# A change to a kernel

A Trainium2 kernel in Tile for eight cores. Each change is traced through the code before it is run; then its result is given, and at the end why.

## The inputs

From the reference program:

~~~python
kernel_name = 'mk_hybrid_d1_jaxref_r8_36182b'
~~~

The reference program's inputs, by name, type and shape, before any split over the cores:

~~~text
L0_attn_a_x: bfloat16 [2, 2048, 128]
L0_attn_a_Wq: bfloat16 [128, 128]
L0_attn_a_bq: bfloat16 [128]
L0_attn_a_Wk: bfloat16 [128, 128]
L0_attn_a_bk: bfloat16 [128]
L0_attn_a_Wv: bfloat16 [128, 128]
L0_attn_a_bv: bfloat16 [128]
L0_attn_a_Wo: bfloat16 [128, 128]
L0_attn_a_bo: bfloat16 [128]
L0_attn_b_W_up: bfloat16 [128, 128]
L0_attn_b_W_v: bfloat16 [128, 128]
L0_attn_b_W_proj: bfloat16 [128, 128]
L0_attn_b_identity: bfloat16 [128]
L0_attn_b_W_scan_raw: bfloat16 [128, 128]
L0_ffn_Wg: bfloat16 [128, 16]
L0_ffn_w1: bfloat16 [16, 128, 512]
L0_ffn_w2: bfloat16 [16, 512, 128]
~~~

## The kernel

This version passes the check below. Parts that the changes do not touch are left out, as marked.

~~~python
import numpy as np
import concourse.bass as bass
import concourse.tile as tile
from concourse import mybir
F32 = mybir.dt.float32
F16 = mybir.dt.float16
BF16 = mybir.dt.bfloat16
ALU = mybir.AluOpType
ACTF = mybir.ActivationFunctionType
AX = mybir.AxisListType
P = 128
CAP = 80
NE = 16
NS = NE * CAP
SAFE = 70.0
SEED = 1
GROUP = [list(range(8))]
PAD = 64
H = 64
def input_shard_spec():
    return {"L0_attn_a_x": ("core_a", None, None)}
def _polar_coeffs(l, n):
    out, u = [], 1.0
    for _ in range(n):
        if l / u >= 1 - 5e-6:
            c = ((15 / 8) / u, (-10 / 8) / u**3, (3 / 8) / u**5)
        else:
            q, r = (3 * l + u) / 4, (l + 3 * u) / 4
            for _ in range(100):
                A = np.array([[l, l**3, l**5, 1], [q, q**3, q**5, -1], [r, r**3, r**5, 1], [u, u**3, u**5, -1]])
# ... lines 31 to 38 left out
def kernel(tc, ins, outs):
    K(tc, ins, outs).run()
class Order:
    LAT = {("DVE", "DVE"): 0.127, ("DVE", "PE"): 0.149, ("DVE", "ACT"): 0.128, ("DVE", "POOL"): 0.155,
# ... lines 43 to 45 left out
    MODE = 0.1085
    def __init__(self):
        self.ops, self.stream, self.kind = [], 0, 0
    def add(self, eng, dur, fn, deps, lock=None, unlock=None, mode=None, load=0.0, bank=None):
        self.ops.append((eng, dur, fn, sorted(set(deps)), lock, unlock, (self.stream, self.kind), mode, load, bank))
        self.kind += 1
        return len(self.ops) - 1
    def plan(self, users, holds, prio, look):
        ops, n, LAT = self.ops, len(self.ops), self.LAT
        left = [len(o[3]) for o in ops]
        ready, avail = {i for i in range(n) if not left[i]}, [0.0] * n
        free, held, lock_free, order, last, now, uses = {}, {}, {}, [], 0.0, None, {}
        while ready:
# ... lines 59 to 93 left out
            for u in users[i]:
# ... lines 95 to 98 left out
                if not left[u]:
                    ready.add(u)
        assert len(order) == n
        return last, order
    def emit(self, order):
        ops, n = self.ops, len(self.ops)
        if order is None:
            users, holds, tail = [[] for _ in ops], {}, [o[1] for o in ops]
# ... lines 107 to 130 left out
class K:
    def __init__(self, tc, ins, outs):
        self.tc, self.nc, self.out = tc, tc.nc, outs[0]
        self.safe, self.order = False, None
        self.i = {k.replace("L0_", ""): v for k, v in ins.items()}
    def const(self, arr, name, dt, eng=None):
        nc = self.nc
        t = self.cp.tile(list(arr.shape), dt, name=name)
        np_dt = {F32: np.float32, F16: np.float16, BF16: mybir.dt.np(BF16) if hasattr(mybir.dt, "np") else None}[dt]
        if dt == BF16:
            import ml_dtypes
            np_dt = ml_dtypes.bfloat16
        d = nc.inline_tensor(np.ascontiguousarray(arr.astype(np_dt)), name="c_" + name)
        (eng or nc.sync).dma_start(out=t[:], in_=d[:])
        return t
    def core_const(self, arr, name, dt, idx):
        import ml_dtypes
        nc = self.nc
        t = self.cp.tile(list(arr.shape[1:]), dt, name=name)
        np_dt = {F32: np.float32, F16: np.float16, BF16: ml_dtypes.bfloat16}[dt]
        a2 = np.ascontiguousarray(arr.astype(np_dt).reshape(arr.shape[0], P, -1))
        d = nc.inline_tensor(a2, name="c_" + name)
        o = t[:]
        if len(t.shape) > 2:
            o = o.rearrange({3: "p a b -> p (a b)", 4: "p a b c -> p (a b c)"}[len(t.shape)])
        nc.sync.dma_start(out=o.unsqueeze(1) if False else o, in_=d[bass.ds(idx, 1), :, :].rearrange("o p f -> p (o f)"))
        return t
    def run(self):
# ... lines 159 to 161 left out
        self.j = pid % 4
        with tc.sbuf_pool(name="const", bufs=1) as self.cp, tc.sbuf_pool(name="persist", bufs=1) as self.pp:
            with tc.manual_schedule(engines={mybir.EngineType.SP, mybir.EngineType.PE}):
                self.setup()
# ... lines 166 to 178 left out
    def setup(self):
        nc, tc, i = self.nc, self.tc, self.i
        cp, pp = self.cp, self.pp
        xb = i["attn_a_x"]
        self.epsc = pp.tile([P, 1], F32, name="epsc")
        nc.vector.memset(self.epsc[:], 1e-5)
        self.xo = pp.tile([P, 4, P], BF16, name="xo")
        self.xall = pp.tile([P, 16, P], BF16, name="xall")
        self.wnat = pp.tile([P, 8, P], BF16, name="wnat")
        self.bqk = pp.tile([P, 2], BF16, name="bqk")
        self.bvo = pp.tile([P, 2, P], BF16, name="bvo")
# ... lines 190 to 194 left out
        nc.scalar.dma_start(out=self.wnat[:, 0, :], in_=i[names[0]][:, :])
        nc.sync.dma_start(out=self.xo[:].unsqueeze(2), in_=xv[:, :, bass.ds(self.j, 1), :])
        nc.scalar.dma_start(out=self.xall[:, 0:1, :], in_=xr[:, 0:1, :])
        self.idh = self.const(eye, "idh", F16)
# ... lines 199 to 210 left out
        nc.sync.dma_start(out=self.wnat[:, 7, :], in_=i[names[7]][:, :])
        self.idf = self.const(eye, "idf", F32)
        for q in range(1, 4):
            nc.sync.dma_start(out=self.xall[:, 4 * q:4 * q + 4, :], in_=xr[:, 4 * q:4 * q + 4, :])
# ... lines 215 to 219 left out
        self.st = [pp.tile([P, 4, PAD + P], F16, name="st%d" % k) for k in range(10)]
        self.at = [pp.tile([H, 4, 32], F16, name="at%d" % k) for k in range(2)]
        self.zeros = pp.tile([P, 512], F16, name="zeros")
        self.onec = pp.tile([P, 1], F16, name="onec")
        self.abad = pp.tile([P, 1], F16, name="abad")
        self.cnt = pp.tile([1, 3], mybir.dt.int32, name="cnt")
        self.wgc = pp.tile([P, NE], F32, name="wgc")
        self.boc = pp.tile([P, 1], F32, name="boc")
        self.bob = pp.tile([P, 1], BF16, name="bob")
        nc.sync.dma_start(out=self.bob[:], in_=i["attn_a_bo"][:].rearrange("(p o) -> p o", o=1))
        self.xT = pp.tile([P, 512], F32, name="xT")
        self.x1 = pp.tile([P, 4, P], F32, name="x1")
        self.x2 = pp.tile([P, 4, P], F32, name="x2")
        self.x3 = pp.tile([P, 4, P], F32, name="x3")
        self.x4 = pp.tile([P, 4, P], BF16, name="x4")
    def setup_late(self):
        nc, tc, i = self.nc, self.tc, self.i
        cp, pp = self.cp, self.pp
        wgb = self.wgb = pp.tile([P, NE], BF16, name="wgb")
        nc.sync.dma_start(out=wgb[:], in_=i["ffn_Wg"][:, :])
        self.wg = pp.tile([P, NE], F32, name="wg")
# ... lines 241 to 243 left out
        L = np.triu(np.ones((P, P)), 1)
# ... lines 245 to 279 left out
        def shift(s):
            G, H = np.zeros((P, P)), np.zeros((P, P))
            for gg_ in range(4):
                for dd in range(32):
                    src = gg_ - s
                    if src >= 0:
                        G[32 * src + dd, 32 * gg_ + dd] = 1
                    else:
                        H[32 * (src + 4) + dd, 32 * gg_ + dd] = 1
            return G, H
        self.sh = self.const(np.stack(shift(1) + shift(2), 1), "sh", F16)
        G, H = shift(1)
# ... lines 292 to 299 left out
        idn = self.idn = pp.tile([P, 4], BF16, name="idn")
        for gg_ in range(4):
            nc.sync.dma_start(out=idn[32 * gg_:32 * gg_ + 32, :], in_=i["attn_b_identity"][:].rearrange("(l d) -> d l", d=32))
        self.ident = pp.tile([P, 4], F16, name="ident")
        self.w1 = pp.tile([P, NE, 512], BF16, name="w1")
        self.w2 = pp.tile([P, NE, 4, P], BF16, name="w2")
# ... lines 306 to 308 left out
    def late_casts(self):
        nc = self.nc
        nc.vector.tensor_copy(out=self.wg[:], in_=self.wgb[:])
        nc.vector.tensor_copy(out=self.ident[:], in_=self.idn[:])
        nc.vector.tensor_copy(out=self.boc[:], in_=self.bob[:])
        nc.gpsimd.memset(self.zeros[:], 0.0)
        nc.gpsimd.memset(self.onec[:], 1.0)
        nc.gpsimd.memset(self.abad[:], 0.0)
        for s in self.st:
            nc.gpsimd.tensor_copy(out=s[:, :, 0:PAD], in_=self.ident[:].unsqueeze(2).to_broadcast([P, 4, PAD]))
        for a in self.at:
            nc.gpsimd.memset(a[:], 0.0)
    def ln(self, pool, x, n, tag, outs):
        nc = self.nc
        st = pool.tile([P, n, 6], F32, name="st_" + tag)
        mv = pool.tile([P, n, 2], F32, name="mv_" + tag)
        rs = pool.tile([P, n], F32, name="rs_" + tag)
        for k in range(n):
            nc.vector.bn_stats(out=st[:, k, :], in_=x[:, k, :])
        for k in range(n):
            nc.vector.bn_aggr(out=mv[:, k, :], in_=st[:, k, :])
        nc.scalar.activation(rs[:], mv[:, :, 1], ACTF.Ln, bias=self.epsc[:])
        nc.scalar.activation(rs[:], rs[:], ACTF.Exp, scale=-0.5)
        for k in range(n):
            for o in outs:
                nc.vector.tensor_scalar(o[:, k, :], x[:, k, :], mv[:, k, 0:1], rs[:, k:k + 1], ALU.subtract, ALU.mult)
    def attention(self):
        nc, tc = self.nc, self.tc
        with tc.sbuf_pool(name="att", bufs=1) as ap, tc.sbuf_pool(name="attp", bufs=6) as ppool:
            self._attention(ap, ppool)
    def _attention(self, ap, ppool):
        nc, tc, pp = self.nc, self.tc, self.pp
        xno = ap.tile([P, 4, P], F16, name="xno")
        xn = ap.tile([P, 16, P], F16, name="xn")
        wT = pp.tile([P, 8, P], BF16, name="wT")
        xnT = ap.tile([P, 16, P], F16, name="xnT")
        xnoT = ap.tile([P, 4, P], F16, name="xnoT")
        kT = ap.tile([P, 2048], F16, name="kT")
        qT = ap.tile([P, 512], F16, name="qT")
        qx = ap.tile([P, 8, 512], F16, name="qx")
        va = ap.tile([P, 16, 16, 10], BF16, name="va")
        att = ap.tile([P, 4, P], F16, name="att")
        attT = ap.tile([P, 4, P], F16, name="attT")
        bqs = ap.tile([P, 2], F32, name="bqs")
        xb = ap.tile([P, 4, P], F32, name="xbo")
        xbT = ap.tile([P, 512], F32, name="xbT")
        self.wT = wT
        nc.gpsimd.memset(va[:, :, :, 8:9], 1.0)
        nc.vector.tensor_copy(out=bqs[:], in_=self.bqk[:])
        with tc.psum_pool(name="psx", bufs=1) as pS, tc.psum_pool(name="psm", bufs=2) as pM:
            po = [pS.tile([P, 512], F32, name="po%d" % b) for b in range(2)]
            for b in range(2):
                nc.vector.memset(po[b][:], 0.0)
            psv = [pS.tile([P, 2, 512], F32, name="S%d" % b) for b in range(2)]
            def wtrans(n, eng):
                ps = pM.tile([P, 512], BF16, name="ptw", tag="m")
                nc.tensor.transpose(ps[:, 0:P], self.wnat[:, n, :], self.idb[:])
                eng(out=wT[:, n, :], in_=ps[:, 0:P])
            act_copy = lambda out, in_: nc.scalar.copy(out, in_)
            wtrans(0, act_copy)
            wtrans(1, act_copy)
            self.ln(ap, self.xo, 4, "xo", [xno])
            ps = pM.tile([P, 512], F16, name="pto", tag="m")
            for g in range(4):
                nc.tensor.transpose(ps[:, g * P:(g + 1) * P], xno[:, g, :], self.idh[:])
            nc.scalar.copy(xnoT[:].rearrange("p g t -> p (g t)"), ps[:])
            nc.vector.tensor_scalar(bqs[:, 0:1], self.bqk[:, 0:1], float(8 ** -0.5), None, ALU.mult)
            nc.vector.tensor_copy(out=bqs[:, 1:2], in_=self.bqk[:, 1:2])
            pq = pM.tile([P, 512], F32, name="pq", tag="m")
            nc.tensor.matmul(pq[:], wT[:, 0, :], xnoT[:].rearrange("p g t -> p (g t)"), start=True, stop=True)
            nc.scalar.activation(qT[:], pq[:], ACTF.Identity, bias=bqs[:, 0:1], scale=float(8 ** -0.5))
            wtrans(2, act_copy)
            def chunk_ln(k0, k1):
                self.ln(ap, self.xall[:, k0:k1, :], k1 - k0, "xa%d" % k0, [xn[:, k0:k1, :]])
            def chunk_pe(k0, k1):
                ps = pM.tile([P, 512], F16, name="pta", tag="m")
                for k in range(k0, k1):
                    nc.tensor.transpose(ps[:, (k - k0) * P:(k - k0 + 1) * P], xn[:, k, :], self.idh[:])
                o, i_ = xnT[:, k0:k1, :].rearrange("p g t -> p (g t)"), ps[:, 0:(k1 - k0) * P]
                if k0 == 0:
                    nc.scalar.copy(o, i_)
                else:
                    nc.vector.tensor_copy(out=o, in_=i_)
            def chunk_kv(k0, k1):
                n = k1 - k0
                pk = pM.tile([P, 512], F32, name="pk", tag="m")
                nc.tensor.matmul(pk[:, 0:n * P], wT[:, 1, :], xnT[:, k0:k1, :].rearrange("p g t -> p (g t)"), start=True, stop=True)
                if k0 == 0:
                    nc.scalar.activation(kT[:, k0 * P:k1 * P], pk[:, 0:n * P], ACTF.Identity, bias=bqs[:, 1:2])
                else:
                    nc.vector.tensor_scalar(kT[:, k0 * P:k1 * P], pk[:, 0:n * P], bqs[:, 1:2], None, ALU.add)
                pv = pM.tile([P, 4, P], F32, name="pv", tag="m")
                for k in range(n):
                    nc.tensor.matmul(pv[:, k, :], xnT[:, k0 + k, :], wT[:, 2, :], start=True, stop=True)
                nc.vector.tensor_tensor(va[:, k0:k1, :, 0:8], pv[:, 0:n].rearrange("p k (h d) -> p k h d", d=8),
                                        self.bvo[:, 0, :].rearrange("p (h d) -> p h d", d=8).unsqueeze(1).to_broadcast([P, n, 16, 8]), ALU.add)
            chunk_ln(0, 1)
            chunk_pe(0, 1)
            qmask = lambda s: nc.vector.tensor_scalar(qx[:, s, :], qT[:], self.hmask[:, s:s + 1], None, ALU.mult)
            for s in range(2):
                qmask(s)
            chunk_kv(0, 1)
            for s in range(2, 4):
                qmask(s)
            chunk_ln(1, 4)
            self.setup_late()
            steps = []
            for us in ((0, 1), (2,), (3,)):
                for kb in range(16):
                    for u in us:
                        for ss in ([[2 * u], [2 * u + 1]] if kb < 8 else [[2 * u, 2 * u + 1]]):
                            steps.append((u, kb, ss))
            ns = len(steps)
            pts = {}
            def emit_S(i):
                u, kb, ss = steps[i]
                S, n = psv[i % 2], P - 8 * kb
                for si, s in enumerate(ss):
                    for b in range(2):
                        rhs = qx[64 * b:64 * b + 64, s, :].rearrange("p (g t) -> p g t", g=4)[:, :, 8 * kb:]
                        nc.tensor.matmul(S[:, b, 4 * n * si:4 * n * (si + 1)].rearrange("p (g t) -> p g t", g=4),
                                         kT[64 * b:64 * b + 64, kb * P:(kb + 1) * P], rhs, start=True, stop=True,
                                         tile_position=(64 * b, 0))
            def emit_exp(i):
                u, kb, ss = steps[i]
                S, n, nh = psv[i % 2], P - 8 * kb, 2 * len(ss)
                pt = ppool.tile([P, 1024], BF16, name="pt", tag="pt")
                ptv = pt[:, 0:nh * 4 * n]
                nc.scalar.activation(ptv.rearrange("p (b f) -> p b f", b=2), S[:, :, 0:4 * n * len(ss)], ACTF.Exp)
                band = ptv.rearrange("p (h g t) -> p h g t", h=nh, g=4)[:, :, :, 0:8]
                nc.vector.tensor_tensor(band, band, self.mask[:].unsqueeze(1).to_broadcast([P, nh, 4, 8]), ALU.mult)
                v = ptv.rearrange("p (h g t) -> p h g t", h=nh, g=4)
                for b in range(2):
                    for si, s in enumerate(ss):
                        pts.setdefault((u, kb), {})[2 * b + s - 2 * u] = v[:, b * len(ss) + si]
            def emit_PV(u, kb, heads):
                for c in (0, 2, 1, 3) if len(heads) < 4 else range(4):
                    if c not in heads:
                        continue
                    nc.tensor.matmul(po[u % 2][32 * c:32 * c + 9, :].rearrange("p (g t) -> p g t", g=4)[:, :, 8 * kb:],
                                     va[:, kb, 8 * (c // 2) + 2 * u + c % 2, 0:9], heads[c],
                                     start=(kb == 0), stop=(kb == 15), tile_position=(0, 32 * c), skip_group_check=True)
            def norm(u):
                raw = ppool.tile([P, 512], F32, name="raw", tag="raw", bufs=2)
                nc.vector.tensor_copy(out=raw[:], in_=po[u % 2][:])
                yield 1.0
                pb = pM.tile([P, 512], F32, name="pb", tag="m")
                for g in range(4):
                    nc.tensor.transpose(pb[:, g * P:(g + 1) * P], raw[:, g * P:(g + 1) * P], self.idf[:])
                pbv = pb[:].rearrange("p (g c d) -> p g c d", g=4, c=4)
                rc = ppool.tile([P, 4, 4], F32, name="rc", tag="rc", bufs=2)
                nc.vector.reciprocal(rc[:], pbv[:, :, :, 8])
                for b in range(2):
                    nc.vector.tensor_tensor(att[:, :, 64 * b + 16 * u:64 * b + 16 * u + 16].rearrange("p g (i d) -> p g i d", i=2),
                                            pbv[:, :, 2 * b:2 * b + 2, 0:8],
                                            rc[:, :, 2 * b:2 * b + 2].unsqueeze(3).to_broadcast([P, 4, 2, 8]), ALU.mult)
                yield
            def side():
                cks = ((1, 4), (4, 8), (8, 12), (12, 16))
                for q, ck in enumerate(cks):
                    chunk_pe(*ck)
                    yield (0.5 if q == 0 else 1.0)
                    chunk_kv(*ck)
                    if q < 3:
                        chunk_ln(*cks[q + 1])
                    yield (2.0 if q == 0 else 5.0)
                self.late_casts()
                for s in range(4, 8):
                    qmask(s)
                for n in (3, 4, 5, 6):
                    wtrans(n, nc.vector.tensor_copy)
                    yield 3.0
                yield 1.0
                ones = ap.tile([P, P], F32, name="wones")
                nc.gpsimd.memset(ones[:], -1.0 / P)
                yield 1.0
                ps = pM.tile([P, 512], F32, name="pwg", tag="m")
                nc.tensor.matmul(ps[:, 0:NE], ones[:], self.wg[:], start=True, stop=True)
                nc.vector.tensor_tensor(self.wgc[:], self.wg[:], ps[:, 0:NE], ALU.add)
                yield 2.0
                ps = pM.tile([P, 512], BF16, name="pxo", tag="m")
                for g in range(4):
                    nc.tensor.transpose(ps[:, g * P:(g + 1) * P], self.xo[:, g, :], self.idb[:])
                nc.vector.tensor_scalar(xbT[:], ps[:], self.boc[:], None, ALU.add)
                nc.gpsimd.tensor_tensor(xb[:], self.xo[:], self.bvo[:, 1, :].unsqueeze(1).to_broadcast([P, 4, P]), ALU.add)
                yield 2.0
                nrm = ap.tile([16, 6], F32, name="nrm")
                for k in range(5):
                    sq = ppool.tile([P, 512], BF16, name="sq", tag="sq", bufs=2)
                    a = qT[:] if k == 4 else kT[:, 512 * k:512 * k + 512]
                    nc.gpsimd.tensor_tensor(sq[:], a, a, ALU.mult)
                    yield 2.0
                    ps = pM.tile([P, 512], F32, name="pnr", tag="m")
                    nc.tensor.matmul(ps[0:16, :], self.hsum[:], sq[:], start=True, stop=True)
                    nc.vector.tensor_reduce(nrm[:, k:k + 1], ps[0:16, :], AX.X, ALU.max)
                    yield 2.0
                nc.vector.tensor_reduce(nrm[:, 5:6], nrm[:, 0:4], AX.X, ALU.max)
                nc.vector.tensor_scalar(nrm[:, 5:6], nrm[:, 5:6], nrm[:, 4:5], SAFE * SAFE, ALU.mult, ALU.is_lt)
                nc.vector.tensor_scalar(self.abad[0:16, :], nrm[:, 5:6], -1000.0, 1000.0, ALU.mult, ALU.add)
                yield
            gens, now = [[0.0, side()], [4.0, self.polar(ap, pM)]], 0.0
            emit_S(0)
            emit_S(1)
            ready = []
            def flush():
                while ready:
                    u, kb = ready.pop(0)
                    emit_PV(u, kb, pts.pop((u, kb)))
                    if kb == 15:
                        gens.append([now, norm(u)])
            for i in range(ns):
                emit_exp(i)
                if i + 2 < ns:
                    emit_S(i + 2)
                flush()
                u, kb, ss = steps[i]
                if len(pts[(u, kb)]) == 4:
                    ready.append((u, kb))
                now += 0.05 + len(ss) * 8 * (P - 8 * kb) * 0.00084
                for gen in list(gens):
                    if gen[0] <= now:
                        d = next(gen[1], self)
                        if d is self:
                            gens.remove(gen)
                        else:
                            gen[0] = max(gen[0] + (d or 1.6), now)
            flush()
            for gen in gens:
                for _ in gen[1]:
                    pass
            ps = pM.tile([P, 512], F16, name="pat", tag="m")
            for g in range(4):
                nc.tensor.transpose(ps[:, g * P:(g + 1) * P], att[:, g, :], self.idh[:])
            nc.scalar.copy(attT[:].rearrange("p g t -> p (g t)"), ps[:])
            pt = pM.tile([P, 512], F32, name="pxT", tag="m")
            nc.tensor.matmul(pt[:], wT[:, 3, :], attT[:].rearrange("p g t -> p (g t)"), start=True, stop=True)
            nc.vector.tensor_tensor(self.xT[:], pt[:], xbT[:], ALU.add)
            px = pM.tile([P, 4, P], F32, name="px", tag="m")
# ... lines 547 to 549 left out
    def safe_attention(self):
        with self.tc.sbuf_pool(name="sat", bufs=1) as ap, self.tc.sbuf_pool(name="satp", bufs=2) as sp, self.tc.psum_pool(name="sap", bufs=1) as pS, \
                self.tc.psum_pool(name="sam", bufs=2) as pM:
            self._safe_attention(ap, sp, pS, pM)
    def _safe_attention(self, ap, sp, pS, pM):
        nc, wT = self.nc, self.wT
        t = lambda nm, dt, *sh: ap.tile([P] + list(sh), dt, name="s_" + nm)
        xno, xnoT, xn, xnT = t("xno", F16, 4, P), t("xnoT", F16, 512), t("xn", F16, 4, P), t("xnT", F16, 4, P)
        kT, qT, qx = t("kT", F16, 2048), t("qT", F16, 512), t("qx", F16, 8, 512)
        va, att, attT = t("va", BF16, 16, 16, 10), t("att", F16, 4, P), t("attT", F16, 512)
        bqs, tpos, key, bias = t("bqs", F32, 2), t("tpos", F32, 4), t("key", F16, 2048), t("bias", F32, 2048)
        def tr(dst, src, ident, dt):
            ps = pM.tile([P, 512], dt, name="s_tr", tag="m")
            for g in range(4):
                nc.tensor.transpose(ps[:, g * P:(g + 1) * P], src[:, g, :], ident[:])
            nc.vector.tensor_copy(out=dst, in_=ps[:])
# ... lines 566 to 575 left out
        pq = pM.tile([P, 512], F32, name="s_pq", tag="m")
# ... lines 577 to 580 left out
        for c in range(4):
            self.ln(ap, self.xall[:, 4 * c:4 * c + 4, :], 4, "sx%d" % c, [xn])
            tr(xnT[:].rearrange("p g t -> p (g t)"), xn, self.idh, F16)
            pk = pM.tile([P, 512], F32, name="s_pk", tag="m")
            nc.tensor.matmul(pk[:], wT[:, 1, :], xnT[:].rearrange("p g t -> p (g t)"), start=True, stop=True)
            nc.vector.tensor_scalar(kT[:, 512 * c:512 * c + 512], pk[:], bqs[:, 1:2], None, ALU.add)
            pv = pM.tile([P, 4, P], F32, name="s_pv", tag="m")
            for k in range(4):
                nc.tensor.matmul(pv[:, k, :], xnT[:, k, :], wT[:, 2, :], start=True, stop=True)
            nc.vector.tensor_tensor(va[:, 4 * c:4 * c + 4, :, 0:8], pv[:].rearrange("p k (h d) -> p k h d", d=8),
                                    self.bvo[:, 0, :].rearrange("p (h d) -> p h d", d=8).unsqueeze(1).to_broadcast([P, 4, 16, 8]), ALU.add)
        for g in range(4):
            nc.vector.tensor_scalar(bias[:], key[:], tpos[:, g:g + 1], -1e30, ALU.is_gt, ALU.mult)
            for h in range(16):
                b, s = h // 8, h % 8
                S = pS.tile([P, 2048], F32, name="s_S", tag="S")
# ... lines 597 to 599 left out
                sm = sp.tile([P, 2048], F32, name="s_sm", tag="sm")
                nc.vector.tensor_tensor(sm[:], S[:], bias[:], ALU.add)
                m = sp.tile([P, 1], F32, name="s_m", tag="m")
                nc.vector.tensor_reduce(m[:], sm[:], AX.X, ALU.max)
                nc.vector.tensor_scalar(m[:], m[:], -1.0, None, ALU.mult)
                pe = sp.tile([P, 16, P], BF16, name="s_pe", tag="pe")
                nc.scalar.activation(pe[:].rearrange("p k t -> p (k t)"), sm[:], ACTF.Exp, bias=m[:])
                peT = sp.tile([P, 16, P], BF16, name="s_peT", tag="peT")
                for c in range(4):
                    tr(peT[:, 4 * c:4 * c + 4, :].rearrange("p k t -> p (k t)"), pe[:, 4 * c:4 * c + 4, :], self.idb, BF16)
                o = pM.tile([P, 16], F32, name="s_o", tag="o")
                for k in range(16):
                    nc.tensor.matmul(o[:, 0:9], peT[:, k, :], va[:, k, h, 0:9], start=(k == 0), stop=(k == 15))
                rc = sp.tile([P, 1], F32, name="s_rc", tag="rc")
                nc.vector.reciprocal(rc[:], o[:, 8:9])
                nc.vector.tensor_scalar(att[:, g, 8 * h:8 * h + 8], o[:, 0:8], rc[:], None, ALU.mult)
        tr(attT[:], att, self.idh, F16)
        px = pM.tile([P, 4, P], F32, name="s_px", tag="m")
        for g in range(4):
            nc.tensor.matmul(px[:, g, :], attT[:, g * P:(g + 1) * P], wT[:, 3, :], start=True, stop=True)
        nc.vector.tensor_tensor(self.x1[:], self.xo[:], px[:], ALU.add)
        nc.vector.tensor_tensor(self.x1[:], self.x1[:], self.bvo[:, 1, :].unsqueeze(1).to_broadcast([P, 4, P]), ALU.add)
        tr(self.xT[:], self.x1, self.idf, F32)
    def polar(self, ap, pM):
        nc = self.nc
        co = _polar_coeffs(1e-5, 10)
        aI = ap.tile([P, 10, P], F32, name="paI")
        for it in range(10):
            nc.gpsimd.tensor_scalar(aI[:, it, :], self.idf[:], co[it][0], None, ALU.mult)
        X = ap.tile([P, P], F32, name="pX0")
        nc.vector.tensor_copy(out=X[:], in_=self.wnat[:, 7, :])
        ones = ap.tile([P, P], F32, name="pones")
        nc.gpsimd.memset(ones[:], 1.0)
        ps = pM.tile([P, 512], F32, name="pp", tag="m")
        nc.tensor.matmul(ps[:, 0:P], X[:], X[:], start=True, stop=True)
        sq = ap.tile([P, P], F32, name="psq")
        nrm = ap.tile([P, 1], F32, name="pnrm")
        nc.scalar.activation(sq[:], ps[:, 0:P], ACTF.Square, accum_out=nrm[:])
        yield
        ps = pM.tile([P, 512], F32, name="pp", tag="m")
        nc.tensor.matmul(ps[:, 0:1], ones[:], nrm[:], start=True, stop=True)
        sc = ap.tile([P, 1], F32, name="psc")
        nc.scalar.activation(sc[:], ps[:, 0:1], ACTF.Ln)
        nc.scalar.activation(sc[:], sc[:], ACTF.Exp, scale=-0.25)
        Xs = ap.tile([P, P], F32, name="pXs")
        nc.vector.tensor_scalar(Xs[:], X[:], sc[:], None, ALU.mult)
        yield
        ps = pM.tile([P, 512], F32, name="pp", tag="m")
        nc.tensor.transpose(ps[:, 0:P], Xs[:], self.idf[:])
        XT = ap.tile([P, P], F32, name="pXT0")
        nc.vector.tensor_copy(out=XT[:], in_=ps[:, 0:P])
        yield
        X = Xs
        for it, (a, b, c) in enumerate(co):
            ps = pM.tile([P, 512], F32, name="pp", tag="m")
            nc.tensor.matmul(ps[:, 0:P], X[:], X[:], start=True, stop=True)
            A = ap.tile([P, P], F32, name="pA", tag="pA", bufs=2)
            nc.vector.tensor_copy(out=A[:], in_=ps[:, 0:P])
            bA = ap.tile([P, P], F32, name="pbA", tag="pbA", bufs=2)
            nc.vector.scalar_tensor_tensor(bA[:], A[:], b, aI[:, it, :], ALU.mult, ALU.add)
            yield
            ps = pM.tile([P, 512], F32, name="pp", tag="m")
            nc.tensor.matmul(ps[:, 0:P], A[:], A[:], start=True, stop=True)
            B = ap.tile([P, P], F32, name="pB", tag="pB", bufs=2)
            nc.vector.scalar_tensor_tensor(B[:], ps[:, 0:P], c, bA[:], ALU.mult, ALU.add)
            yield
            ps = pM.tile([P, 512], F32, name="pp", tag="m")
            nc.tensor.matmul(ps[:, 0:P], XT[:], B[:], start=True, stop=True)
            nc.tensor.matmul(ps[:, P:2 * P], B[:], XT[:], start=True, stop=True)
            XX = ap.tile([P, 2, P], F32, name="pXX", tag="pXX", bufs=2)
            nc.vector.tensor_copy(out=XX[:].rearrange("p a b -> p (a b)"), in_=ps[:, 0:2 * P])
            X, XT = XX[:, 0, :], XX[:, 1, :]
            yield
        Wh = ap.tile([P, P], F16, name="pWh")
        nc.vector.tensor_copy(out=Wh[:], in_=X)
        self.wx = self.pp.tile([P, 4, 2, P], F16, name="wx")
        for l in range(4):
            ps = pM.tile([P, 512], F32, name="pp", tag="m")
            nc.tensor.matmul(ps[:, 0:P], self.sel[:, l, :], Wh[:], start=True, stop=True)
            for b in range(2):
                nc.vector.tensor_scalar(self.wx[:, l, b, :], ps[:, 0:P], self.par[:, b:b + 1], None, ALU.mult)
            yield
    def ffn(self, x, xT, tag, xo):
        with self.tc.sbuf_pool(name=tag, bufs=1) as ap:
            with self.tc.psum_pool(name=tag + "ps", bufs=2) as pM, self.tc.psum_pool(name=tag + "po", bufs=1) as pO, \
                    self.tc.manual_schedule(engines={mybir.EngineType.PE}):
                self._ffn(x, xT, tag, xo, ap, pM, pO)
    def dense(self, x, xo, ap, pM, xn16, oh, gv):
        nc = self.nc
        xnT = ap.tile([P, 512], F16, name="dxnT")
        h = ap.tile([P, 4, 512], F16, name="dh")
        w = ap.tile([P, 4, NE], F32, name="dw")
        acc = ap.tile([P, 4, P], F32, name="dacc")
        nc.vector.tensor_copy(out=acc[:], in_=x[:])
        nc.vector.tensor_tensor(w[:], oh, gv[:].unsqueeze(2).to_broadcast([P, 4, NE]), ALU.mult)
        ps = pM.tile([P, 512], F16, name="dpt", tag="m")
        for g in range(4):
            nc.tensor.transpose(ps[:, g * P:(g + 1) * P], xn16[:, g, :], self.idh[:])
        nc.vector.tensor_copy(out=xnT[:], in_=ps[:])
        for e in range(NE):
            for k in range(4):
                ph = pM.tile([P, 512], F32, name="dph", tag="m")
                nc.tensor.matmul(ph[:], self.w1[:, e, k:512:4], xnT[:], start=True, stop=True)
                nc.scalar.activation(h[:, k, :], ph[:], ACTF.Relu)
            for g in range(4):
                py = pM.tile([P, P], F32, name="dpy", tag="y")
                for k in range(4):
                    nc.tensor.matmul(py[:], h[:, k, g * P:(g + 1) * P], self.w2[:, e, k, :], start=(k == 0), stop=(k == 3))
                nc.vector.scalar_tensor_tensor(acc[:, g, :], py[:], w[:, g, e:e + 1], acc[:, g, :], ALU.mult, ALU.add)
        nc.vector.tensor_copy(out=xo[:], in_=acc[:])
    def _ffn(self, x, xT, tag, xo, ap, pM, pO):
        nc, tc = self.nc, self.tc
        t = lambda nm, dt=F32, sh=(4, NE): ap.tile([P] + list(sh), dt, name=nm)
        bc = lambda a: a.unsqueeze(2).to_broadcast([P, 4, NE])
        tt, ts, stt, red, mm = nc.vector.tensor_tensor, nc.vector.tensor_scalar, nc.vector.scalar_tensor_tensor, nc.vector.tensor_reduce, nc.tensor.matmul
        pl = pM.tile([P, 4, NE], F32, name="pl", tag="m")
        for g in range(4):
            mm(pl[:, g, :], xT[:, g * P:(g + 1) * P], self.wgc[:], start=True, stop=True)
        mx = t("mx", sh=(4,))
        red(mx[:], pl[:], AX.X, ALU.max)
        eq = t("eq")
        tt(eq[:], pl[:], bc(mx[:]), ALU.is_ge)
        tt(eq[:], eq[:], self.rev[:], ALU.mult)
        val = t("val", sh=(4,))
        red(val[:], eq[:], AX.X, ALU.max)
        snd = t("snd", F16, (9, NE))
        oh, pre, tot = snd[:, 0:4, :], snd[:, 4:8, :], snd[:, 8, :]
        tt(oh, self.rev[:], bc(val[:]), ALU.is_equal)
        pc = pM.tile([P, 4, NE], F32, name="pc", tag="m")
        for g in range(4):
            mm(pc[:], self.Lh[:], oh[:, g, :].unsqueeze(1).to_broadcast([P, 4, NE]), start=(g == 0), stop=False, skip_group_check=True)
        for g in range(3):
            mm(pc[:, g + 1:4, :], self.idh[:], oh[:, g, :].unsqueeze(1).to_broadcast([P, 3 - g, NE]), start=False, stop=(g == 2), skip_group_check=True)
        nc.gpsimd.memset(pre[:, 0, :], 0.0)
        if tag == "f1":
            nc.gpsimd.tensor_copy(out=pre[:, 0, 0:1], in_=self.abad[:])
# ... lines 736 to 745 left out
        xn16 = ap.tile([P, 4, P], F16, name="xn16")
# ... lines 747 to 760 left out
        def logits():
            tt(lm[:], pl[:], bc(mx[:]), ALU.subtract)
            nc.gpsimd.tensor_tensor(lm[:], lm[:], bc(rs[:]), ALU.mult)
        gm, gl, gv = t("gm"), t("gl", sh=(4,)), t("gv", sh=(4,))
        wv = t("wv", F16, (8, 2 * 64))
        def validity0():
            nc.scalar.activation(lm[:], lm[:], ACTF.Exp)
            red(gs[:], lm[:], AX.X, ALU.add)
            nc.vector.reciprocal(gate[:], gs[:])
            nc.gpsimd.tensor_tensor(wv[:, :, 0:64], rcv[:, :, 64:128], self.rB[:, :, 0:1].to_broadcast([P, 8, 64]), ALU.mult)
            nc.gpsimd.tensor_tensor(wv[:, :, 64:128], rcv[:, :, 0:64], self.rB[:, :, 1:2].to_broadcast([P, 8, 64]), ALU.mult)
        def validity1():
            pv = pM.tile([P, 4, NE], F32, name="pv_", tag="m")
            for r in range(8):
                mm(pv[:], self.rA[:, r, :], rcv[:, r, 128:144].unsqueeze(1).to_broadcast([P, 4, NE]), start=(r == 0), stop=False)
            for r in range(8):
                for k in range(2):
# ... lines 778 to 781 left out
            if not self.safe:
                i = int(tag == "f2")
                pn = pM.tile([P, 512], F32, name="pn", tag="m")
# ... lines 785 to 797 left out
        slot, ov, slh = t("slot", sh=(4,)), t("ov", sh=(4,)), t("slh", F16, (4,))
# ... lines 799 to 808 left out
        psb = pM.tile([P, 512], F32, name="psb", tag="m")
        for g in range(4):
            mm(psb[0:CAP, g * P:(g + 1) * P], slh[:, g:g + 1].to_broadcast([P, CAP]), self.idh[:], start=True, stop=True)
        slb = ap.tile([CAP, 512], F16, name="slb")
        nc.scalar.copy(slb[:], psb[0:CAP, :])
        logits()
        xg = t("xg", F16, (NS,))
        def gather(c):
            a, b = bounds[c] * CAP, bounds[c + 1] * CAP
            pg = pM.tile([P, 512], F32, name="pg", tag="m")
            for g in range(4):
                mm(pg[:, 0:b - a], xn16[:, g, :], ohs[:, g, a:b], start=(g == 0), stop=(g == 3))
            nc.scalar.copy(xg[:, a:b], pg[:, 0:b - a])
        ohT = ap.tile([CAP, NE, 512], F16, name="ohT")
        y = ap.tile([CAP, NE, P], F16, name="y")
        po = pO.tile([P, 4, P], F32, name="po")
        hs = {}
        def up(e):
            ts(ohT[:, e, :], slb[:], self.iota_k[0:CAP, e:e + 1], None, ALU.is_equal)
            ph = pM.tile([P, 4, CAP], F32, name="ph", tag="h")
            for k in range(4):
                mm(ph[:, k, :], self.w1[:, e, k:512:4], xg[:, e * CAP:(e + 1) * CAP], start=True, stop=True)
            h = ap.tile([P, 4, CAP], F16, name="h", tag="h", bufs=4)
            nc.scalar.activation(h[:], ph[:], ACTF.Relu)
            hs[e] = h
        def down(e):
            h = hs.pop(e)
            py = pM.tile([P, P], F32, name="py", tag="y")
            for k in range(4):
                mm(py[0:CAP, :], h[:, k, :], self.w2[:, e, k, :], start=(k == 0), stop=(k == 3))
            nc.vector.tensor_copy(out=y[:, e, :], in_=py[0:CAP, :])
        def back(e):
            for g in range(4):
                mm(po[:, g, :], ohT[:, e, g * P:(g + 1) * P], y[:, e, :], start=False, stop=(e == NE - 1 and g == 3), skip_group_check=True)
# ... lines 843 to 861 left out
    def combine(self, od, h, L, R, new, deps):
        nc = self.nc
        T = self.st_tiles[h]
        vb, pv, ps, v, prod, mx, e, at, aT, pz, ab, zq, S2, lr, r, zr, y, zc = (T[k] for k in
            ("vb", "pv", "ps", "v", "prod", "mx", "e", "at", "aT", "pz", "ab", "zq", "S2", "lr", "r", "zr", "y", "zc"))
        mm, tt, act = nc.tensor.matmul, nc.vector.tensor_tensor, nc.scalar.activation
        fl = lambda x: x[:].rearrange("p l t -> p (l t)")
        def f_v():
            for b in range(2):
                for l in range(4):
                    for a in range(2):
                        mm(pv[:, a, H * b:H * b + H], self.wx[64 * a:64 * a + 64, l, b, :], y[64 * a:64 * a + 64, l, :],
                           start=(l == 0), stop=(l == 3), tile_position=(64 * a, 0))
        def f_p(l, n):
            tt(prod[:, l:l + n], L[:, l:l + n, :].unsqueeze(2).to_broadcast([P, n, 4, H]), R.unsqueeze(1).to_broadcast([P, n, 4, H]), ALU.mult)
        sc = ps[0:H, 256:320].rearrange("p (g c) -> p g c", g=4)
        sc3 = ps[0:H, 256:320].rearrange("p (q m) -> p q m", m=4)
        def f_sc(l0, l1):
            for l in range(l0, l1):
                for m in range(4):
                    mm(sc[:, :, 4 * l + m], prod[:, l, m, :], self.bones[:], start=True, stop=True)
        def f_bc():
            for l in range(4):
                for g in range(4):
                    mm(vb[g // 2][:, g % 2, H * l:H * l + H], self.slm[32 * g:32 * g + 32, l, :], aT[32 * g:32 * g + 32, :], start=True, stop=True, tile_position=(32 * g, 0))
        def f_ss():
            for l in range(4):
                mm(q[:, H * l:H * l + H], self.ssum[:, l, :], aT[:], start=True, stop=True)
        pbv = [x[:, :, 0:4 * H].rearrange("p g (l t) -> p g l t", l=4) for x in vb]
        vbc = lambda g0: v[:, g0:g0 + 2, :].unsqueeze(2).to_broadcast([P, 2, 4, H])
        z, q, pT = T["z"], ps[:, 256:256 + 4 * H], ps[:, 320:320 + H]
        def f_k(g0):
            for g in (g0, g0 + 1):
                mm(z[32 * g:32 * g + 32, :], self.stk[:], pz[:, g].rearrange("p l t -> p (l t)"), start=True, stop=True, tile_position=(0, 32 * g), skip_group_check=True)
        def f_n():
            for l in range(4):
                mm(q[:, H * l:H * l + H], self.nones[:, l, :], zq[:, l, :], start=False, stop=(l == 3), skip_group_check=True)
        A = od.add
        od.stream, od.kind = h, 0
        Y = A("POOL", 0.623, lambda: nc.gpsimd.tensor_tensor(y[:], L, R, ALU.add), deps)
        PV = A("PE", 0.477, f_v, [Y], lock="v", mode="64x128", bank=("w", ("v0", "v1")))
        SV = A("ACT", 0.264, lambda: nc.scalar.copy(v[:].rearrange("p (a b) t -> p a (b t)", a=2), pv[:, :, 0:2 * H]), [PV], unlock="v", bank=("r", ("v0", "v1")))
        C = []
# ... lines 905 to 907 left out
        MX = A("DVE", 0.131, lambda: nc.vector.tensor_reduce(mx[:], sc3, AX.X, ALU.max), C, bank=("r", (h,)))
        E_ = A("DVE", 0.135, lambda: tt(e[:], sc3, mx[:].unsqueeze(2).to_broadcast([H, 16, 4]), ALU.subtract), [MX], bank=("r", (h,)))
        AT = A("ACT", 0.147, lambda: act(at[:, :, 0:16], e[:].rearrange("p (g l) m -> p g (l m)", g=4), ACTF.Exp, scale=float(32 ** -0.5)), [E_])
        TR = A("PE", 0.053, lambda: mm(pT, at[:].rearrange("p g c -> p (g c)"), self.idh[0:H, 0:H], start=True, stop=True), [AT], mode="64x128", load=0.02, bank=("w", (h,)))
        TC = A("DVE", 0.131, lambda: nc.vector.tensor_copy(out=aT[:], in_=pT), [TR], bank=("r", (h,)))
        BC = A("PE", 0.27, f_bc, [TC], lock="pb", mode="32x128")
        SS = A("PE", 0.212, f_ss, [TC], mode="128x128", bank=("w", (h,)))
        AB = A("ACT", 0.478, lambda: nc.scalar.copy(ab[:], pbv[1]), [BC], unlock="pb")
        Z0 = A("DVE", 0.602, lambda: tt(pz[:, 0:2], pbv[0], vbc(0), ALU.mult), [BC, SV], unlock="pb")
        S2_ = A("ACT", 0.264, lambda: act(S2[:], q, ACTF.Square, scale=1e-4), [SS], bank=("r", (h,)))
        Z1 = A("DVE", 0.335, lambda: tt(pz[:, 2:4], ab[:], vbc(2), ALU.mult), [AB, SV])
        NS_ = A("PE", 0.213, lambda: mm(q, self.idb[:], S2[:], start=True, stop=False, skip_group_check=True), [S2_], mode="128x128", bank=("w", (h,)))
        K0 = A("PE", 0.213, lambda: f_k(0), [Z0], mode="128x32", bank=("w", ("v%d" % h,)))
        K1 = A("PE", 0.213, lambda: f_k(2), [Z1], mode="128x32", bank=("w", ("v%d" % h,)))
        ZQ = A("ACT", 0.264, lambda: act(fl(zq), z, ACTF.Square), [K0, K1], bank=("r", ("v%d" % h,)))
        N_ = A("PE", 0.212, f_n, [ZQ, NS_], mode="128x128")
        LN = A("ACT", 0.264, lambda: act(lr[:], q, ACTF.Ln), [N_], bank=("r", (h,)))
        EX = A("ACT", 0.307, lambda: act(r[:], lr[:], ACTF.Exp, scale=-0.5), [LN])
        ZC = A("ACT", 0.264, lambda: nc.scalar.copy(fl(zc), z), [K0, K1], bank=("r", ("v%d" % h,)))
        ZR = A("DVE", 0.202, lambda: tt(fl(zr), fl(zc), r[:], ALU.mult), [EX, ZC])
        return [A("DVE", 0.202, lambda: tt(new, zr[:], L, ALU.add), [ZR])]
    def scan(self):
        nc, tc, pp = self.nc, self.tc, self.pp
        with tc.sbuf_pool(name="scan", bufs=1) as ap, tc.sbuf_pool(name="scw", bufs=2) as sp:
            st = self.st
            q0 = ap.tile([P, 4, P], F16, name="q0")
            vb = ap.tile([P, 4, P], F16, name="vb")
            qa = ap.tile([P, 8, 4, P], F16, name="qa")
            xn = ap.tile([P, 4, P], F16, name="xns")
            xT = ap.tile([P, 4, P], F16, name="xTs")
            wpx = ap.tile([P, 4, P], F16, name="wpx")
            with tc.psum_pool(name="sc0", bufs=2) as pM:
                self.ln(ap, self.x2, 4, "sc", [xn])
                pt = pM.tile([P, 512], F16, name="pt", tag="t")
# ... lines 942 to 944 left out
                for w, dst in ((4, q0), (5, vb)):
                    pq = pM.tile([P, 4, P], F32, name="pq", tag="q")
# ... lines 947 to 955 left out
                wph = ap.tile([P, P], F16, name="wph")
                nc.vector.tensor_copy(out=wph[:], in_=self.wT[:, 6, :])
                pw = pM.tile([P, 4, P], F32, name="pw", tag="q")
# ... lines 959 to 961 left out
                px2 = pM.tile([P, 512], F32, name="px2", tag="q")
                for g in range(4):
                    nc.tensor.transpose(px2[:, g * P:(g + 1) * P], self.x2[:, g, :], self.idf[:])
                x2T = ap.tile([P, 512], F32, name="x2T")
                nc.scalar.copy(x2T[:], px2[:])
                aa = [None] + [ap.tile([P, 4, P], F16, name="aa%d" % k) for k in (1, 2, 3)]
                for k in (1, 2, 3):
                    src = nc.tensor.snap((self.pid // 4) * 4 + (self.pid + (4 - k)) % 4, min_val=0, max_val=7) if False else (self.pid // 4) * 4 + (self.pid + (4 - k)) % 4
                    qs = qa[:, bass.ds(src, 1), :, :].rearrange("p o l t -> p (o l) t")
                    pa = pM.tile([P, 4, P], F32, name="pa", tag="q")
                    nc.tensor.matmul(pa[:], self.shc[:, 2 * k - 2, :], qs, start=True, stop=False)
                    nc.tensor.matmul(pa[:, :, 1:P], self.shc[:, 2 * k - 1, :], qs[:, :, 0:P - 1], start=False, stop=False)
                    nc.tensor.matmul(pa[:, :, 0:1], self.shc[:, 2 * k - 1, :], self.ident[:].unsqueeze(2), start=False, stop=True)
                    nc.scalar.copy(aa[k][:], pa[:])
            with tc.psum_pool(name="scv", bufs=1) as pV, tc.manual_schedule(engines={mybir.EngineType.PE, mybir.EngineType.Activation, mybir.EngineType.DVE, mybir.EngineType.Pool}):
                vbt = [pV.tile([P, 2, 512], F32, name="vb%d" % k) for k in range(2)]
                pvt = pV.tile([P, 2, 512], F32, name="pvt")
                self.st_tiles = []
                for h in range(2):
                    m = lambda nm, dt, *sh: ap.tile([P] + list(sh), dt, name=nm + str(h))
                    hf = lambda nm, dt, *sh: ap.tile([H] + list(sh), dt, name=nm + str(h))
                    self.st_tiles.append(dict(
                        vb=vbt, pv=pvt, z=pvt[:, h, 256:256 + 4 * H], ps=pV.tile([P, 512], F32, name="ps%d" % h),
# ... lines 985 to 987 left out
                q1 = ap.tile([P, 4, P], F16, name="q1")
                q1m = ap.tile([P, 4, P], F16, name="q1m")
                fx = ap.tile([P, 4], F32, name="fx")
                hs = lambda a, h: a[:, :, H * h:H * h + H]
                od = Order()
                def fix():
                    nc.vector.tensor_tensor(fx[:], q1m[:, :, 0], self.ident[:], ALU.subtract)
                    nc.vector.scalar_tensor_tensor(q1m[:, :, 0], fx[:], self.fix[:], self.ident[:], ALU.mult, ALU.add)
# ... lines 996 to 1003 left out
                def f_pl(h, s, c):
                    o, pl = PAD + H * h, self.st_tiles[h]["ps"][:, 0:4 * H].rearrange("p (l t) -> p l t", l=4)
                    nc.tensor.matmul(pl, self.sh[:, 2 * s - 2, :], c[:, :, o:o + H], start=True, stop=False)
                    nc.tensor.matmul(pl, self.sh[:, 2 * s - 1, :], c[:, :, o - 1:o + H - 1], start=False, stop=True)
                def f_lf(h):
                    nc.scalar.copy(self.st_tiles[h]["lf"][:].rearrange("p l t -> p (l t)"), self.st_tiles[h]["ps"][:, 0:4 * H])
# ... lines 1010 to 1028 left out
            qv = ap.tile([P, 4, P], F16, name="qv")
            nc.vector.tensor_tensor(qv[:], st[cur][:, :, PAD:], vb[:], ALU.mult)
            with tc.psum_pool(name="scy", bufs=1) as pY:
                pt = pY.tile([P, 4, 512], F32, name="pyT")
                py = pY.tile([P, 4, 512], F32, name="py")
# ... lines 1034 to 1041 left out
    def store(self):
        nc, tc = self.nc, self.tc
        with tc.sbuf_pool(name="fin", bufs=1) as ap:
            ev = ap.tile([P, 4, 8, P], BF16, name="ev")
            with tc.collective(replica_groups=GROUP, shared_outs=[ev[:]], sems=1) as cc:
                (sem,) = cc.sems
                cc.remote_dma_broadcast_einops(ev[:], self.x4[:], remote_sem=sem, repeat="R p g c -> S p g R c")
                cc.wait_inc(sem, 16, acquire=[ev[:]])
            ov = self.out.rearrange("b (p g j) c -> b p g (j c)", g=4, j=4)
            for b in range(2):
                (nc.sync if b else nc.scalar).dma_start(out=ov[b], in_=ev[:, :, 4 * b:4 * b + 4, :].rearrange("p g j c -> p g (j c)"))
~~~

## The check

Each version is built for the chip and then run in the instruction-level simulator with its race detector on. The run must end, and the outputs must be finite and agree with the reference within bounds. A version can fail by a data race, a semaphore race, a deadlock, NaN or inf, wrong values, a read of memory that it has not written, or a refusal by the build. The simulator fills memory that was never written with NaN and refuses most reads of bytes that still belong to an earlier tile. Tile gives a tile its slot at its first write; tiles of one tag take their slots in the order in which the code first writes them, while other ready work may be reordered; a deadlock over slots is found when the kernel is built. The race detector takes semaphore waits and drains, with what follows from them, as order. Queue order serves between TensorE's matmuls and transposes, except in the row-tile case below; on another engine it does not order a compute instruction's write after an earlier compute instruction's read, whatever the distance. It also counts as data races, when nothing orders them, two engines on one PSUM bank and 32-partition quadrant, reads included; two matmuls from different row tiles of one tiling mode into one bank and quadrant; and two Pool instructions in which different Q7 cores both read or both write the same 16 partitions, the cores being counted from each operand's start partition. A wait on an engine's compute instruction covers its earlier compute instructions. Most reads of SBUF or PSUM bytes last written under another tensor's name are refused, padding included.

## Change 1, to the kernel above

~~~diff
--- before.py
+++ after.py
@@ -390,6 +390,9 @@
                 else:
                     nc.vector.tensor_copy(out=o, in_=i_)
             def chunk_kv(k0, k1):
+                for _ in chunk_kv2(k0, k1):
+                    pass
+            def chunk_kv2(k0, k1):
                 n = k1 - k0
                 pk = pM.tile([P, 512], F32, name="pk", tag="m")
                 nc.tensor.matmul(pk[:, 0:n * P], wT[:, 1, :], xnT[:, k0:k1, :].rearrange("p g t -> p (g t)"), start=True, stop=True)
@@ -397,6 +400,7 @@
                     nc.scalar.activation(kT[:, k0 * P:k1 * P], pk[:, 0:n * P], ACTF.Identity, bias=bqs[:, 1:2])
                 else:
                     nc.vector.tensor_scalar(kT[:, k0 * P:k1 * P], pk[:, 0:n * P], bqs[:, 1:2], None, ALU.add)
+                yield 0.6
                 pv = pM.tile([P, 4, P], F32, name="pv", tag="m")
                 for k in range(n):
                     nc.tensor.matmul(pv[:, k, :], xnT[:, k0 + k, :], wT[:, 2, :], start=True, stop=True)
@@ -455,6 +459,8 @@
                 pb = pM.tile([P, 512], F32, name="pb", tag="m")
                 for g in range(4):
                     nc.tensor.transpose(pb[:, g * P:(g + 1) * P], raw[:, g * P:(g + 1) * P], self.idf[:])
+                    if g < 3:
+                        yield 0.7
                 pbv = pb[:].rearrange("p (g c d) -> p g c d", g=4, c=4)
                 rc = ppool.tile([P, 4, 4], F32, name="rc", tag="rc", bufs=2)
                 nc.vector.reciprocal(rc[:], pbv[:, :, :, 8])
@@ -468,7 +474,8 @@
                 for q, ck in enumerate(cks):
                     chunk_pe(*ck)
                     yield (0.5 if q == 0 else 1.0)
-                    chunk_kv(*ck)
+                    for d in chunk_kv2(*ck):
+                        yield d
                     if q < 3:
                         chunk_ln(*cks[q + 1])
                     yield (2.0 if q == 0 else 5.0)
@@ -665,6 +672,7 @@
             yield
             ps = pM.tile([P, 512], F32, name="pp", tag="m")
             nc.tensor.matmul(ps[:, 0:P], XT[:], B[:], start=True, stop=True)
+            yield 0.8
             nc.tensor.matmul(ps[:, P:2 * P], B[:], XT[:], start=True, stop=True)
             XX = ap.tile([P, 2, P], F32, name="pXX", tag="pXX", bufs=2)
             nc.vector.tensor_copy(out=XX[:].rearrange("p a b -> p (a b)"), in_=ps[:, 0:2 * P])
~~~

### Trace

1. The diff, hunk by hunk.
   - `chunk_kv` becomes a wrapper that drains `chunk_kv2`; it touches `pk`, tag "m".
   - `yield 0.6` goes between the `pk` evacuation and the allocation of `pv`.
   - `norm`: `yield 0.7` after transposes g = 0, 1, 2 into `pb`, tag "m".
   - `side`: chunk calls become `for d in chunk_kv2(*ck): yield d`.
   - `polar`: `yield 0.8` between the two matmuls into one `ps` ("pp", tag "m").

2. Does the wrapper alter the direct call? `chunk_kv(0, 1)` runs the generator to its end, so the same instructions come out in the same order. It closes there.

3. Does `chunk_kv2` suspend with a PSUM tile half used? At `yield 0.6`, `pk` has had its one matmul and its one reader has been issued; `pv` does not exist yet. No later instruction is needed to free `pk`. `chunk_ln` and the next `chunk_pe` still follow the drained generator. The delay moves `side` by one extra resumption per chunk; chunk 1 to 4 lands near the first few microseconds of `now`. Whether kb = 1 scores still meet written `kT` depends on the `kT` write, which precedes the yield, so it moves no later for the first chunk.

4. What does `pM` hold? `tc.psum_pool(name="psm", bufs=2)`, and every tile uses `tag="m"`: two slots. `po` takes 2 banks, `psv` 4, `pM` 2, so all 8 banks are used. A suspended `norm` keeps a `pb` whose last transpose and readers (`reciprocal`, two `tensor_tensor`) are not issued yet. A suspended `polar` keeps a `pp` in the same state. Can three generators need the two slots?

5. Timing of `now`. In the first pass, kb < 8 adds 0.2 + 0.02688n for n = 128 … 72, in all 23.10; kb ≥ 8 adds 0.1 + 0.02688n for n = 64 … 8, in all 8.54. The pass ends at 31.645. The last step adds 0.1575.
   - At u = 1, kb = 15, `flush` appends `norm(0)` at 31.487; at 31.645 it copies `raw` and yields 1.0, next due 32.487.
   - The next trip (u = 2, kb = 0) appends `norm(1)` at 31.645. `now` = 32.555: `norm(0)` allocates `pb` and does g0, due 33.187; `norm(1)` copies `raw`, due 32.645.
   - `now` = 33.465: `norm(0)` g1, due 33.887; `norm(1)` allocates its own `pb` and does g0, due 33.465.
   - `now` = 34.321 (n = 120, step 0.856): `norm(0)` g2, due 34.587; `norm(1)` g1.
   - `now` = 35.178: `norm(0)` g3 and its readers; `norm(1)` g2.
   So both `pb` tiles are open from the end of 33.465 until g3 of `norm(0)` at 35.178.

6. Does `polar` run in that span? It starts at 4.0, with three initial yields of 1.6, then ten rounds of 1.6 + 1.6 + 0.8 + 1.6 = 5.6, so it is active past 60. It stands before both norms in `gens`. A resumption comes at most two trips after the last (2 × 0.856 > 1.6), so at least one falls on 34.321 or 35.178.
   - If that one opens a new `pp`, it is the third live tile.
   - If it is the one after `yield 0.8`, its `pp` was opened one trip earlier. Opened at 33.465, it precedes `norm(1)`'s `pb`, which is then the third. Opened at 34.321, it is itself the third.
   Every phase of `polar` gives three live tiles.

7. Can the third first write be passed by g3 of `norm(0)`? `tc.manual_schedule(engines={... SP, ... PE})` encloses `self.setup()`; what else it encloses is left out, but `setup` prints no PE work and `_attention` relies on a hand-placed PE stream. With PE in program order, the third tile's matmul waits for a slot whose release needs transposes behind it on the same engine. In the 33.465 case the holders are `norm(0)` and `polar`, both with PE work still behind `norm(1)`'s g0. That is a cycle.

8. Does the `polar` split read correctly otherwise? `B` and `XT` rotate with bufs 2, and no new `B` is written within the 0.8. Values are unaffected.

9. Weighing: the slot cycle in tag "m" arises from the emission order alone and is certain if PE is kept in code order, which the unseen extent of the manual block leaves as the one doubt. It is met at build, ahead of any data fault. The forecast is a deadlock over PSUM slots.

Verdict before the run: it deadlocks (chance of passing: 4 in 100).

### Result

The version deadlocked.

~~~text
concourse.bass_interp.DeadlockException: Deadlock detected!
Tile sq_1286 (needed by I-1287, InstTensorTensor from kernel.py::506) is waiting for a slot of tag 'sq' (without tag= or offset=, a tile's tag is its name) of pool 'attp' (bufs=2); all of that tag's slots are held by sq_1126, sq_1203.
Tile pp_1012 (needed by I-1013, InstMatmult from kernel.py::674) is waiting for a slot of tag 'm' of pool 'psm' (bufs=2); all of that tag's slots are held by pb_977, pb_994.
If the tiles on a line above must be live at the same time, raise bufs= for their tag or give some of them another tag.
Core 0, ins I-1014, InstMatmult from kernel.py::461 deadlocked waiting for instruction I-1013, InstMatmult from kernel.py::674 to start in instruction I-1014
Core 0, ins I-1016, InstReciprocal from kernel.py::466 deadlocked waiting for instruction I-1014, InstMatmult from kernel.py::461 to complete in instruction I-1016
Core 0, ins I-1017, InstTensorTensor from kernel.py::468 deadlocked waiting for instruction I-1016, InstReciprocal from kernel.py::466 to complete in instruction I-1017
Core 0, ins I-1017, InstTensorTensor from kernel.py::468 deadlocked waiting for instruction I-1014, InstMatmult from kernel.py::461 to complete in instruction I-1017
Core 0, ins I-1018, InstTensorTensor from kernel.py::468 deadlocked waiting for instruction I-1016, InstReciprocal from kernel.py::466 to complete in instruction I-1018
Core 0, ins I-1018, InstTensorTensor from kernel.py::468 deadlocked waiting for instruction I-1014, InstMatmult from kernel.py::461 to complete in instruction I-1018
Core 0, ins I-1018, InstTensorTensor from kernel.py::468 deadlocked waiting for instruction I-1017, InstTensorTensor from kernel.py::468 to start in instruction I-1018
Core 0, ins I-1019, InstMatmult from kernel.py::461 deadlocked waiting for instruction I-1014, InstMatmult from kernel.py::461 to start in instruction I-1019
[cut]
~~~

## Trying a fix

Steps 4 to 6 of the trace found this fault. `pb_977` and `pb_994` are the two open `pb` tiles of `norm(0)` and `norm(1)`, and `pp_1012` is the third tile. I-1013 at line 674 waits for a slot, and I-1014 at line 461 stands behind it. The `sq` line follows from the blocked stream.

~~~diff
--- before.py
+++ after.py
@@ -457,16 +457,16 @@
                 nc.vector.tensor_copy(out=raw[:], in_=po[u % 2][:])
                 yield 1.0
-                pb = pM.tile([P, 512], F32, name="pb", tag="m")
                 for g in range(4):
-                    nc.tensor.transpose(pb[:, g * P:(g + 1) * P], raw[:, g * P:(g + 1) * P], self.idf[:])
+                    pb = pM.tile([P, 512], F32, name="pb", tag="m")
+                    nc.tensor.transpose(pb[:, 0:P], raw[:, g * P:(g + 1) * P], self.idf[:])
+                    pbv = pb[:, 0:P].rearrange("p (c d) -> p c d", c=4)
+                    rc = ppool.tile([P, 4], F32, name="rc", tag="rc", bufs=2)
+                    nc.vector.reciprocal(rc[:], pbv[:, :, 8])
+                    for b in range(2):
+                        nc.vector.tensor_tensor(att[:, g, 64 * b + 16 * u:64 * b + 16 * u + 16].rearrange("p (i d) -> p i d", i=2),
+                                                pbv[:, 2 * b:2 * b + 2, 0:8],
+                                                rc[:, 2 * b:2 * b + 2].unsqueeze(2).to_broadcast([P, 2, 8]), ALU.mult)
                     if g < 3:
                         yield 0.7
-                pbv = pb[:].rearrange("p (g c d) -> p g c d", g=4, c=4)
-                rc = ppool.tile([P, 4, 4], F32, name="rc", tag="rc", bufs=2)
-                nc.vector.reciprocal(rc[:], pbv[:, :, :, 8])
-                for b in range(2):
-                    nc.vector.tensor_tensor(att[:, :, 64 * b + 16 * u:64 * b + 16 * u + 16].rearrange("p g (i d) -> p g i d", i=2),
-                                            pbv[:, :, 2 * b:2 * b + 2, 0:8],
-                                            rc[:, :, 2 * b:2 * b + 2].unsqueeze(3).to_broadcast([P, 4, 2, 8]), ALU.mult)
                 yield
             def side():
@@ -673,8 +673,10 @@
             ps = pM.tile([P, 512], F32, name="pp", tag="m")
             nc.tensor.matmul(ps[:, 0:P], XT[:], B[:], start=True, stop=True)
+            XX = ap.tile([P, 2, P], F32, name="pXX", tag="pXX", bufs=2)
+            nc.vector.tensor_copy(out=XX[:, 0, :], in_=ps[:, 0:P])
             yield 0.8
-            nc.tensor.matmul(ps[:, P:2 * P], B[:], XT[:], start=True, stop=True)
-            XX = ap.tile([P, 2, P], F32, name="pXX", tag="pXX", bufs=2)
-            nc.vector.tensor_copy(out=XX[:].rearrange("p a b -> p (a b)"), in_=ps[:, 0:2 * P])
+            ps = pM.tile([P, 512], F32, name="pp", tag="m")
+            nc.tensor.matmul(ps[:, 0:P], B[:], XT[:], start=True, stop=True)
+            nc.vector.tensor_copy(out=XX[:, 1, :], in_=ps[:, 0:P])
             X, XT = XX[:, 0, :], XX[:, 1, :]
             yield
~~~

Every tile of tag `m` now gets its last access before its generator yields, so no slot waits for TensorE work of a suspended generator. All the new yields stay. The risks are the smaller views in `norm` and more small Vector instructions. `raw` and `XX` still live across yields, but within two slots each. The `kT` and `va` chunks stay ahead of their first uses: `kT` for kb = 1 is written one trip before `emit_S(4)`. A pass is expected. Chance of passing: 90 in 100.

The patched version passed the check.

The run confirms that the build ends and the outputs agree; the patched version was not run on a chip. The patch cures the fault: no tag "m" tile stays in use over a yield. All added yields stay, but the wide reads of `norm` and the single copy into `XX` are given up for smaller ones. No run tried the `norm` hunk without the `polar` hunk, so the need for the latter is unproven: in the failing run both slots were held by `norm`, and `pp_1012` had not yet reached its own yield.

## Why change 1 failed

The rule, from the message and the code: a tile held across a yield must not need later work on an engine kept in code order when other generators can sleep holding every remaining slot, each with its release behind later work on that engine too, and one more first write of the tag stands ahead of all that work on the engine. Before the change, `norm` had no yield between its transposes and readers, and `polar` had none between its two matmuls and their copy. Each such tile got its last access before another generator could emit a first write.

On a chip. The build stops while the instructions are being ordered, so no program exists and nothing reaches a chip.

The trace in hindsight. The forecast of a deadlock was right, and for the true cause. Steps 5 and 6 decided it and hold: two open `pb` tiles, then a resumption of `polar`. The bound of two trips also holds, with 1.71 against 1.6.

The failing run settles the doubt of step 7, which rested on the unseen extent of `manual_schedule`: a transpose waited for an earlier matmul to start, so TensorE keeps code order. It also selects among the cases of step 6: a newly opened `pp`, at the `XT` by `B` matmul, was the third tile, and the `reciprocal` that follows in the message fits the 35.178 trip. The patched version passed with that code order left in place.

To carry over. When a yield is put inside the life of a rotating PSUM tile, count how many generators can sleep holding that tag at once. Compare that with `bufs`, and check whether each holder's release lies behind another's first write on an engine kept in code order.
